# A change to a kernel

A Trainium2 kernel in raw Bass for eight cores. Each change is traced through the code before it is run; then its result is given, and at the end why.

## The inputs

From the reference program:

~~~python
kernel_name = 'mk_sandwich_d1_jaxref_2048_db4f90'
def setup_inputs(seed: int = 0):
    np.random.seed(seed)
    _w = jnp.asarray
    def _L0_attn_setup():
        import jax, jax.numpy as jnp
        import numpy as np
        N_HEADS = 32
        N_KV_HEADS = 8
        ROPE_THETA = 10000.0
        def _rope(x):
            B, S, H, D = x.shape
            inv_freq = 1.0 / ROPE_THETA ** (jnp.arange(0, D, 2, dtype=jnp.float32) / D)
            ang = jnp.arange(S, dtype=jnp.float32)[:, None] * inv_freq[None, :]
            cos = jnp.cos(ang)[None, :, None, :].astype(x.dtype)
            sin = jnp.sin(ang)[None, :, None, :].astype(x.dtype)
            x1 = x[..., 0::2]
            x2 = x[..., 1::2]
            r1 = x1 * cos - x2 * sin
            r2 = x1 * sin + x2 * cos
            return jnp.stack([r1, r2], axis=-1).reshape(B, S, H, D)
        key = jax.random.key(seed)
        ks = jax.random.split(key, 5)
        dim, kv_dim = (2048, 512)
        B, S = (2, 1024)
        s = 0.02
        return {'x': jax.random.normal(ks[0], (B, S, dim), dtype=jnp.float32), 'wq': jax.random.normal(ks[1], (dim, dim), dtype=jnp.float32) * s, 'wk': jax.random.normal(ks[2], (dim, kv_dim), dtype=jnp.float32) * s, 'wv': jax.random.normal(ks[3], (dim, kv_dim), dtype=jnp.float32) * s, 'wo': jax.random.normal(ks[4], (dim, dim), dtype=jnp.float32) * s}
    _L0_attn_in = _L0_attn_setup()
    def _L0_ffn_setup():
        import jax, jax.numpy as jnp
        import numpy as np
        @jax.custom_vjp
        def ste_sign(x):
            return jnp.sign(x)
        def _ste_fwd(x):
            return (jnp.sign(x), None)
        def _ste_bwd(_, g):
            return (g,)
        ste_sign.defvjp(_ste_fwd, _ste_bwd)
        D_MODEL = 2048
        D_HIDDEN = 8192
        key = jax.random.key(seed)
        k_x, k_up, k_dn = jax.random.split(key, 3)
        x = jax.random.normal(k_x, (2, 2048, D_MODEL), dtype=jnp.float32)
        up_weight = jax.random.normal(k_up, (D_HIDDEN, D_MODEL), dtype=jnp.float32) * 0.02
        down_weight = jax.random.normal(k_dn, (D_MODEL, D_HIDDEN), dtype=jnp.float32) * 0.02
        up_scale = jnp.ones((D_HIDDEN,), dtype=jnp.float32)
        down_scale = jnp.ones((D_MODEL,), dtype=jnp.float32)
        output_scale = jnp.ones((1,), dtype=jnp.float32)
        return {'x': x, 'up_weight': up_weight, 'down_weight': down_weight, 'up_scale': up_scale, 'down_scale': down_scale, 'output_scale': output_scale}
    _L0_ffn_in = _L0_ffn_setup()
    _d = {
        "L0_attn_x": _L0_attn_in["x"],
        "L0_attn_wq": _L0_attn_in["wq"],
        "L0_attn_wk": _L0_attn_in["wk"],
        "L0_attn_wv": _L0_attn_in["wv"],
        "L0_attn_wo": _L0_attn_in["wo"],
        "L0_ffn_up_weight": _L0_ffn_in["up_weight"],
        "L0_ffn_down_weight": _L0_ffn_in["down_weight"],
        "L0_ffn_up_scale": _L0_ffn_in["up_scale"],
        "L0_ffn_down_scale": _L0_ffn_in["down_scale"],
        "L0_ffn_output_scale": _L0_ffn_in["output_scale"],
    }
    _x0 = _d["L0_attn_x"]
    _d["L0_attn_x"] = jax.random.normal(jax.random.fold_in(jax.random.key(seed), 1), (2, 4096, 2048), dtype=_x0.dtype)
    del _x0
    return _d
~~~

## The kernel

This version passes the check below. Parts that the changes do not touch are left out, as marked.

~~~python
import numpy as np
from contextlib import ExitStack
import concourse.bass as bass
import concourse.mybir as mybir
from concourse.bass_utils import run_bass_kernel_spmd
F32 = mybir.dt.float32
BF16 = mybir.dt.bfloat16
AF = mybir.ActivationFunctionType
ALU = mybir.AluOpType
ENGINES = ("sync", "gpsimd", "tensor", "vector", "scalar")
KB = 1024
NT = 32
class Prog:
# ... lines 14 to 21 left out
    def sem(self, name):
        self.sems[name] = self.stack.enter_context(self.nc.semaphore(name))
        self.cnt[name] = 0
    def do(self, eng, fn, sig=None, inc=1):
# ... lines 26 to 31 left out
    def wait(self, eng, *toks):
        for tok in toks:
            if tok is None:
                continue
            sig, val = tok
            if val <= 0 or self.seen[eng].get(sig, 0) >= val:
                continue
            self.seen[eng][sig] = val
            self.buf[eng].append(("wait", sig, val))
    def now(self, sig):
        return (sig, self.cnt[sig])
    def v(self, fn):
        return self.do("vector", fn, "v")
    def s(self, fn):
        return self.do("scalar", fn, "s")
    def mm(self, out, lhsT, rhs, start, stop, sig=False):
        return self.do("tensor", lambda e: e.matmul(out, lhsT, rhs, start=start, stop=stop),
                       "t" if sig else None)
    def tr(self, out, in_, ident, sig=False):
        return self.do("tensor", lambda e: e.transpose(out, in_, ident), "t" if sig else None)
    def dma(self, eng, out, in_, sig):
        return self.do(eng, lambda e: e.dma_start(out=out, in_=in_), sig, 16)
    def flush(self):
        for eng in ENGINES:
# ... lines 56 to 68 left out
            {"sync": self.block.sync, "gpsimd": self.block.gpsimd, "tensor": self.block.tensor,
             "vector": self.block.vector, "scalar": self.block.scalar}[eng](body)
def build_nc():
# ... lines 72 to 79 stand in the diff
    ups = nc.dram_tensor("ups", [128, 64], F32, kind="ExternalInput")
    dns = nc.dram_tensor("dns", [1, 2048], F32, kind="ExternalInput")
    outsc = nc.dram_tensor("outsc", [1, 1], F32, kind="ExternalInput")
    csn = nc.dram_tensor("csn", [4096, 96], F32, kind="ExternalInput")
# ... lines 84 to 89 stand in the diff
    stack = ExitStack()
    with stack, nc.Block() as block:
        p = Prog(nc, block, stack)
# ... lines 93 to 99 stand in the diff
        epsb = at("epsb", 0.5, 1, F32)
        ebias = at("ebias", 0.5625, 1, F32)
        outs_sb = at("outs_sb", 0.625, 1, F32)
# ... lines 103 to 143 stand in the diff
        hid = [at("hida", Z + 48, 16 * 512, BF16), at("hidb", Z + 80, 16 * 512, BF16)]
        dacc = at("dacc", Z + 112, 8 * 2048, F32)
        sf_sb = at("sf_sb", Z + 176, 2048, F32)
        xr_lo = [at(f"xr_lo{i}", Z + kb, 2048, F32) for i, kb in enumerate((32, 40, 96, 104))]
        bst8 = at("bst8", 1.0625, 8 * 24, F32)
# ... lines 149 to 163 stand in the diff
            if t >= NT:
# ... lines 165 to 189 stand in the diff
        def ln_scalars(b, t_st):
            p.wait("vector", *t_st)
# ... lines 192 to 204 left out
        def front(t):
            if t >= NT:
                return
            b = t % 2
            p.wait("vector", t_x[t], bst_free[b])
            t_st = [p.v(lambda e, k=k: e.bn_stats(bst[b][:, k * 6:k * 6 + 6],
                                                  xb[b][:, k * 512:(k + 1) * 512])) for k in range(4)]
            ln_scalars(b, t_st)
            p.wait("scalar", t_x[t], xn_free[b])
            t_xn[t] = p.s(lambda e: e.activation(xn[b][:], xb[b][:], AF.Identity,
                                                 bias=mv[b][:, 4:5], scale=mv[b][:, 3:4]))
            bst_free[b] = t_xn[t]
# ... lines 217 to 223 stand in the diff
            b = t % 2
            own = t < 8
            toks = []
            for h in range(2):
                p.wait("tensor", t_xn[t], tp_free[h], t_id)
                t_tp = None
                for j in range(8):
                    ic = h * 8 + j
                    t_tp = p.tr(tpP[h][:, j * 128:(j + 1) * 128], xn[b][:, ic * 128:(ic + 1) * 128],
                                id_bf[:], sig=(j == 7))
                xn_free[b] = t_tp
# ... lines 235 to 393 stand in the diff
        ps2 = stack.enter_context(ExitStack())
        sc = [ps2.enter_context(nc.psum_tensor(f"sc{i}", [128, 1024], F32)) for i in range(3)]
# ... lines 396 to 402 stand in the diff
        t_pv = [None] * NS
        pv_free = [None]
        qt_used = {}
        now = [0]
        vec = [0.0]
        def s_mm(s):
            if s >= NS:
                return
            hf, pi, qs, k2 = steps[s]
            pp, j = pi // 4, pi % 4
            if k2 == 0 and qs == 0 and j == 0:
                for t in range(4 * hf, 4 * hf + 4):
# ... lines 415 to 421 stand in the diff
                    t_s[s] = p.mm(sc[s % 3][:, r * 512 + c * 256:r * 512 + c * 256 + 256],
                                  KT[64 * r:64 * r + 64, k0:k0 + 128],
                                  q_[64 * r:64 * r + 64, j * 512 + qs * 256:j * 512 + qs * 256 + 256],
                                  True, True, sig=(c == 1 and r == 1))
            qt_used[hf, pp] = t_s[s]
        def s_exp(s):
            if s >= NS:
                return
            p.wait("scalar", t_s[s], t_eb, t_pv[s - NE] if s >= NE else None)
            t_e[s] = p.s(lambda e: e.activation(ex[s % NE][:], sc[s % 3][:], AF.Exp,
                                                bias=ebias[:], scale=0.125))
        def s_pv(s):
            hf, pi, qs, k2 = steps[s]
            pp = pi // 4
            p.wait("tensor", t_e[s], t_ones, t_ones2)
            if k2 == 0:
# ... lines 438 to 444 stand in the diff
                        pv[:, r * 256:(r + 1) * 256], VT[:, o:o + 128],
# ... lines 446 to 449 left out
        t_ao = {}
        def s_norm(s):
            hf, pi, qs, k2 = steps[s]
# ... lines 453 to 470 stand in the diff
        def until(at_):
            while now[0] < at_ + 0.7:
                yield
        f_free = [None]
        t_wl = {}
        def load_blk(buf, dst, src, row, waits):
            t_wl[buf] = []
            for k in range(4):
                p.wait("gpsimd", *(waits[k] if waits else ()))
# ... lines 480 to 485 stand in the diff
            for ic in range(16):
# ... lines 487 to 519 stand in the diff
        xF_free = [None]
        yF_free = [None, None]
        bF_free = [None, None]
        xn2F_free = [None]
        t_x2T = [None] * 8
        t_n = [None] * 4
        def o_acc(t, q, grab):
# ... lines 527 to 529 left out
            p.wait("tensor", f_free[0])
            tk = None
            for ic in range(16):
                p.wait("tensor", t_wl["wf"][ic // 4], t_ao[0, ic])
                tk = p.mm(fP[:], aoT[0][:, ic * 512 + t * 128: ic * 512 + t * 128 + 128],
# ... lines 535 to 541 stand in the diff
            p.v(lambda e: e.tensor_copy(yF[b][:, q * 512:(q + 1) * 512], fP[:]))
            f_free[0] = p.v(lambda e: e.bn_stats(bst[b][:, q * 6:q * 6 + 6], fP[:]))
            yield from until(vec_busy(1.45))
        def o_scalars(b):
            p.wait("vector", p.now("v"))
# ... lines 547 to 554 left out
        def o_norm(t):
# ... lines 556 to 562 stand in the diff
            t_y = p.v(lambda e: e.tensor_scalar(y[:], y[:], mv[b][:, 3:4], mv[b][:, 4:5], ALU.mult, ALU.add))
            vec_busy(1.4)
# ... lines 565 to 580 left out
            vec_busy(2.8)
# ... lines 582 to 588 stand in the diff
            yield from until(vec_busy(1.5))
            t_n[t] = t_
        def o_turn(t):
            if t_n[t] is None or t_x2T[t] is not None:
                return
            for h in range(2):
                p.wait("tensor", t_n[t], f_free[0])
                t_tp = None
# ... lines 597 to 604 stand in the diff
                    bass.AP(xn2T[0], h * 8 * 512 + t * 128, [[16 * 512, 128], [512, 8], [1, 128]]),
# ... lines 606 to 623 stand in the diff
            load_panels(2, "wp2", [wo_free[0][3][0]])
            for t in (2, 3):
                while t_x2T[t] is None:
# ... lines 627 to 636 stand in the diff
            p.wait("gpsimd", *waits)
            for k in range(4):
                t_wp[q] = p.dma("gpsimd", wo_q[q][:, k * 2048:(k + 1) * 2048],
                                wo[q * 128:(q + 1) * 128, k * 2048:(k + 1) * 2048], sig)
# ... lines 641 to 643 left out
        fill = fills()
        for s in range(3):
            s_mm(s)
        s_exp(0)
# ... lines 648 to 653 stand in the diff
            s_exp(g + 3)
# ... lines 655 to 657 left out
                s_norm(g + 1)
# ... lines 659 to 665 stand in the diff
        ps3 = stack.enter_context(ExitStack())
# ... lines 667 to 669 left out
        t_xn2 = [None] * 8
# ... lines 671 to 679 left out
        def stage_w(n, k, sl, eng="sync"):
            src, row = (upw, (n // 8) * 4 + n % 8) if n % 8 < 4 else (dnw, (n // 8) * 4 + n % 8 - 4)
            p.wait(eng, stg_free[sl])
# ... lines 683 to 698 left out
        def wo_mm(t):
# ... lines 700 to 703 left out
            def one(q, ic):
                p.wait("tensor", *(t_wl["wf"] if q == 0 else [t_wp[q]]))
                p.wait("tensor", t_ao[1, ic])
# ... lines 707 to 721 left out
        def wo_ln(t):
# ... lines 723 to 747 left out
            p.wait("sync", t_xn2[t])
        def wo_turn(t):
            b = t % 2
            wT = woP[b].ap().bitcast(BF16)
            p.wait("tensor", t_xn2[t])
            for h in range(2):
# ... lines 754 to 760 left out
                p.wait("vector", t_tp)
# ... lines 762 to 766 left out
        p.wait("scalar", *att)
# ... lines 768 to 775 stand in the diff
        sign_w(0, 0, 0)
# ... lines 777 to 792 left out
        o_done = t_w[7][3]
# ... lines 794 to 797 left out
        t_da = {}
# ... lines 799 to 805 stand in the diff
        def up(n, hcl, s_):
            U = (n // 8) % 2
            hc = (n % 8) * 4 + hcl
            a = hc % 2
            tk = None
            p.wait("tensor", acc_free[U, a * 2 + s_])
            for ic in range(16):
                p.wait("tensor", t_sign[n, ic // 4])
                tk = p.mm(half[U][:, a * 1024 + s_ * 512: a * 1024 + (s_ + 1) * 512],
# ... lines 815 to 818 left out
            p.wait("vector", tk, t_ups, hid_free[s_])
# ... lines 820 to 824 left out
        def down(n, gr, i, j, bank=None):
# ... lines 826 to 828 left out
            if j == 0:
                p.wait("tensor", acc_free[hb, ib])
# ... lines 831 to 884 left out
        p.wait("tensor", *t_x2T[0:4])
# ... lines 886 to 888 left out
        p.wait("sync", t_x2T[7])
# ... lines 890 to 894 left out
        p.wait("tensor", *t_x2T[4:8])
# ... lines 896 to 899 left out
        for qt in range(4):
            U = qt % 2
# ... lines 902 to 953 left out
        p.wait("sync", p.now("so"))
# ... lines 955 to 957 left out
    order = []
    for pp in range(4):
# ... lines 960 to 966 left out
    csn = np.zeros((4096, 96), np.float32)
# ... lines 968 to 971 left out
def make_in_maps(L0_attn_x, L0_attn_wq, L0_attn_wk, L0_attn_wv, L0_attn_wo,
# ... lines 973 to 975 left out
    def rows(w):
        return np.ascontiguousarray(np.asarray(w).reshape(16, 128, 512).transpose(1, 0, 2)).reshape(128, 8192)
    wq_h = np.asarray(L0_attn_wq).reshape(2048, 32, 64)[:, heads].reshape(16, 128, 4, 512)
# ... lines 979 to 985 stand in the diff
        np.asarray(L0_ffn_down_weight).reshape(4, 512, 4, 16, 128).transpose(2, 0, 4, 3, 1)).reshape(2048, 8192)
    ups = np.ascontiguousarray(np.asarray(L0_ffn_up_scale).reshape(64, 128).T)
    in_maps = []
    for c in range(8):
# ... lines 990 to 996 stand in the diff
            "csn": _tables(qc),
# ... lines 998 to 1009 left out
~~~

## The check

Each version is built for the chip and then run in the instruction-level simulator with its race detector on. The run must end, and the outputs must be finite and agree with the reference within bounds. A version can fail by a data race, a semaphore race, a deadlock, NaN or inf, wrong values, a read of memory that it has not written, or a refusal by the build. The simulator fills memory that was never written with NaN and refuses most reads of bytes that still belong to an earlier tile. The race detector takes semaphore waits and drains, with what follows from them, as order. Queue order serves between TensorE's matmuls and transposes, except in the row-tile case below; on another engine it does not order a compute instruction's write after an earlier compute instruction's read, whatever the distance. It also counts as data races, when nothing orders them, two engines on one PSUM bank and 32-partition quadrant, reads included; two matmuls from different row tiles of one tiling mode into one bank and quadrant; and two Pool instructions in which different Q7 cores both read or both write the same 16 partitions, the cores being counted from each operand's start partition. A wait on an engine's compute instruction covers its earlier compute instructions. Most reads of SBUF or PSUM bytes last written under another tensor's name are refused, padding included.

## Change 1, to the kernel above

~~~diff
--- before.py
+++ after.py
@@ -72,8 +72,7 @@
     nc = bass.Bass("TRN2", target_bir_lowering=False)
     x = nc.dram_tensor("x", [4096, 2048], F32, kind="ExternalInput")
     wq = nc.dram_tensor("wq", [4 * 128, 8192], F32, kind="ExternalInput")
-    wk = nc.dram_tensor("wk", [128, 8192], F32, kind="ExternalInput")
-    wv = nc.dram_tensor("wv", [128, 8192], F32, kind="ExternalInput")
+    wkv = nc.dram_tensor("wkv", [2 * 128, 8192], F32, kind="ExternalInput")
     wo = nc.dram_tensor("wo", [4 * 128, 8192], F32, kind="ExternalInput")
     upw = nc.dram_tensor("upw", [2048, 8192], F32, kind="ExternalInput")
     dnw = nc.dram_tensor("dnw", [2048, 8192], F32, kind="ExternalInput")
@@ -84,6 +83,7 @@
     ident = nc.dram_tensor("ident", [128, 128], F32, kind="ExternalInput")
     out = nc.dram_tensor("out", [1024, 2048], F32, kind="ExternalOutput")
     xr2sp = nc.dram_tensor("xr2sp", [1024, 2048], F32, kind="Internal")
+    xsp = nc.dram_tensor("xsp", [24 * 128, 2048], BF16, kind="Internal")
     base = ((nc.sbuf_base + 63) // 64) * 64
     def at(name, kb, cols, dt, parts=128):
         return nc.alloc_sbuf_tensor_at(name, [parts, cols], dt, offset=base + int(kb * KB))
@@ -93,7 +93,7 @@
         for s in ("t", "v", "s", "x0", "x1", "cs0", "cs1", "cs2", "cs3", "cso", "c0", "c1", "g", "idl", "wql",
                   "wa0", "wa1", "wa2", "wa3", "wb0", "wb1", "wb2", "wb3", "wf0", "wf1", "wf2", "wf3",
                   "wp1", "wp2", "wp3", "sg0", "sg1", "sg2", "sg3",
-                  "xr0", "xr1", "xr2", "xr3", "sp0", "sp1", "sp2", "so"):
+                  "xr0", "xr1", "xr2", "xr3", "sp0", "sp1", "sp2", "so", "xs0", "xs1", "xs2", "rl0", "rl1"):
             p.sem(s)
         id_bf = at("id_bf", 0, 128, BF16)
         ups_sb = at("ups_sb", 0.25, 64, F32)
@@ -103,41 +103,43 @@
         bst = [at(f"bst{i}", 0.6875 + 0.125 * i, 24, F32) for i in range(2)]
         mv = [at(f"mv{i}", 0.9375 + 0.0625 * i, 8, F32) for i in range(2)]
         cs_own = at("cs_own", 1.0625, 8 * 96, F32)
-        kqF = at("kqF", 4.0625, 512, BF16)
-        Z = 5.125
+        Z = 4.125
         KT = at("KT", Z, 4 * 4096, BF16)
-        VT = at("VT", Z + 32, 32 * 768, BF16)
+        VT = at("VT", Z + 32, 4 * 32 * 192, BF16)
         xnT_own = at("xnT_own", Z + 80, 16 * 1024, BF16)
         aoT = [at(f"aoT{i}", Z + 128 + 16 * i, 16 * 512, BF16) for i in range(2)]
-        QTa = [at(f"QTa{i}", Z + 160 + 4 * i, 4 * 512, BF16) for i in range(2)]
-        QTb = [at(f"QTb{i}", Z + 168 + 4 * i, 4 * 512, BF16) for i in range(4)]
-        wstg = [at(f"wstg{i}", Z + 48 + 8 * i, 2048, F32) for i in range(4)]
-        wq0_sb = at("wq0_sb", Z + 64, 16 * 512, BF16)
-        wk_sb = at("wk_sb", Z + 112, 16 * 512, BF16)
-        wv_sb = at("wv_sb", Z + 128, 16 * 512, BF16)
-        xb = [at(f"xb{i}", Z + 144 + 8 * i, 2048, F32) for i in range(2)]
-        xn = [at(f"xn{i}", Z + 172 + 4 * i, 2048, BF16) for i in range(2)]
-        xnT_rg = [at(f"xnT_rg{i}", Z + 180 + 4 * i, 2048, BF16) for i in range(2)]
-        rpS = [at(f"rpS{i}", Z + 188 + 2 * i, 512, F32) for i in range(2)]
-        kqS = [at(f"kqS{i}", Z + 192 + i, 512, BF16) for i in range(4)]
-        cs_rg = [at(f"cs_rg{i}", Z + 196 + 0.375 * i, 96, F32) for i in range(4)]
+        QT = [[at(f"QT{h}{i}", Z + 160 + 8 * h + 4 * i, 4 * 512, BF16) for i in range(2)] for h in range(2)]
+        wstg = [at(f"wstg{i}", Z + kb, 2048, F32) for i, kb in enumerate((56, 64, 72, 184))]
+        wkv0 = at("wkv0", Z + 112, 16 * 512, BF16)
+        wq0 = [at(f"wq0_{i}", Z + 128 + 16 * i, 16 * 512, BF16) for i in range(2)]
+        xb = [at(f"xb{i}", Z + 16 + 8 * i, 2048, F32) for i in range(2)]
+        xn = [at(f"xn{i}", Z + 176 + 4 * i, 2048, BF16) for i in range(2)]
+        xnT_rg = [at(f"xnT_rg{i}", Z + 56 + 4 * i, 2048, BF16) for i in range(3)]
+        rpS = [at(f"rpS{i}", Z + 192 + 2 * i, 512, F32) for i in range(2)]
+        kS = [at(f"kS{i}", Z + 196 + 0.5 * i, 256, BF16) for i in range(2)]
+        qS = [at(f"qS{i}", Z + 197 + i, 512, BF16) for i in range(2)]
+        cs_rg = [at(f"cs_rg{i}", Z + 199 + 0.375 * i, 96, F32) for i in range(4)]
         wqA = at("wqA", Z + 112, 16 * 512, BF16)
-        wqB = at("wqB", Z + 144, 16 * 512, BF16)
+        W2 = at("W2", Z + 176, 16 * 512, BF16)
+        xnT_rl = [at(f"xnT_rl{i}", Z + 136 + 4 * i, 2048, BF16) for i in range(2)]
+        rpF = [at(f"rpF{i}", Z + 152 + 2 * i, 512, F32) for i in range(2)]
+        kqF = at("kqF", Z + 156, 512, BF16)
+        kF = at("kF", Z + 157, 256, BF16)
+        cs_f = [at(f"cs_f{i}", Z + 158 + 0.375 * i, 96, F32) for i in range(2)]
         NE = 4
-        ex = [at(f"ex{i}", Z + 184 + 2 * i, 1024, BF16) for i in range(NE)]
-        nsA = at("nsA", Z + 192, 512, F32)
-        den = at("den", Z + 196, 256, F32)
-        rpF = [at(f"rpF{i}", Z + 198 + 2 * i, 512, F32) for i in range(2)]
+        ex = [at(f"ex{i}", Z + 192 + 2 * i, 1024, BF16) for i in range(NE)]
+        nsA = at("nsA", Z + 200, 512, F32)
+        den = at("den", Z + 202, 256, F32)
         wo0 = at("wo0", Z + 80, 16 * 512, BF16)
         xn2T = [at("xn2Ta", Z + 96, 16 * 512, BF16), at("xn2Tb", Z + 32, 16 * 512, BF16)]
         yF = [at(f"yF{i}", Z + 112 + 8 * i, 2048, F32) for i in range(2)]
-        xresF = at("xresF", 1.0625, 1024, F32)
-        xn2F = at("xn2F", Z + 198, 2048, BF16)
+        xn2F = at("xn2F", Z + 160, 2048, BF16)
+        xresF = at("xresF", Z + 164, 1024, F32)
         wo_q = [wo0, at("wo1", Z + 112, 16 * 512, BF16), at("wo2", Z + 128, 16 * 512, BF16),
-                at("wo3", Z + 160, 16 * 512, BF16)]
+                at("wo3", Z + 176, 16 * 512, BF16)]
         yb = [at(f"yb{i}", Z + 8 * i, 2048, F32) for i in range(2)]
-        xres = [at(f"xres{i}", Z + 184 + 8 * i, 2048, F32) for i in range(2)]
-        xn2 = [at(f"xn2_{i}", Z + 176 + 4 * i, 2048, BF16) for i in range(2)]
+        xres = [at("xres0", Z + 160, 2048, F32), at("xres1", Z + 192, 2048, F32)]
+        xn2 = [at(f"xn2_{i}", Z + 168 + 4 * i, 2048, BF16) for i in range(2)]
         pan = [at("pan0", Z + 16, 16 * 512, BF16), at("pan1", Z, 16 * 512, BF16)]
         stg_kb = [64, 72, 184, 192]
         stg = [at(f"stg{i}", Z + stg_kb[i], 2048, F32) for i in range(4)]
@@ -149,15 +151,15 @@
         mv8 = at("mv8", 2.0, 8 * 8, F32)
         ps0 = stack.enter_context(ExitStack())
         tpP = [ps0.enter_context(nc.psum_tensor(f"tpP{i}", [128, 1024], BF16)) for i in range(2)]
-        kP = [ps0.enter_context(nc.psum_tensor(f"kP{i}", [128, 512], F32)) for i in range(2)]
-        vP = [ps0.enter_context(nc.psum_tensor(f"vP{i}", [128, 512], F32)) for i in range(2)]
-        qP = ps0.enter_context(nc.psum_tensor("qP", [128, 512], F32))
+        kvP = [ps0.enter_context(nc.psum_tensor(f"kvP{i}", [128, 512], F32)) for i in range(2)]
+        qP = [ps0.enter_context(nc.psum_tensor(f"qP{i}", [128, 512], F32)) for i in range(2)]
         ktP = ps0.enter_context(nc.psum_tensor("ktP", [128, 512], BF16))
+        qtP = ps0.enter_context(nc.psum_tensor("qtP", [128, 512], BF16))
         t_eb = p.v(lambda e: e.memset(ebias[:], -20.0))
         t_eps = p.v(lambda e: e.memset(epsb[:], 1e-5))
         t_id = p.dma("gpsimd", id_bf[:], ident[:], "idl")
         t_ones = p.do("gpsimd", lambda e: e.memset(
-            bass.AP(VT, 64, [[32 * 768, 128], [192, 40], [1, 64]]), 1.0), "g")
+            bass.AP(VT, 64, [[32 * 768, 128], [192, 64], [1, 64]]), 1.0), "g")
         t_x = [None] * NT
         xb_free = [None, None]
         def load_x(t):
@@ -165,25 +167,21 @@
                 return
             p.wait("sync", xb_free[t % 2])
             t_x[t] = p.dma("sync", xb[t % 2][:], x[t * 128:(t + 1) * 128, :], "x%d" % (t % 2))
-        stg_use = [None] * 4
-        def load_w(src, k):
-            p.wait("sync", stg_use[k])
-            return p.dma("sync", wstg[k][:], src[:, k * 2048:(k + 1) * 2048], "sg%d" % k)
-        def cast_w(dst, k, t_l):
-            eng = "vector" if k % 2 == 0 else "scalar"
+        def load_w(k):
+            return p.dma("sync", wstg[k][:], wkv[0:128, k * 2048:(k + 1) * 2048], "sg%d" % k)
+        def cast_w(k, t_l, eng):
             p.wait(eng, t_l)
-            if k % 2 == 0:
-                tok = p.v(lambda e: e.tensor_copy(dst[:, k * 2048:(k + 1) * 2048], wstg[k][:]))
-            else:
-                tok = p.s(lambda e: e.copy(dst[:, k * 2048:(k + 1) * 2048], wstg[k][:]))
-            stg_use[k] = tok
-            return tok
+            d = wkv0[:, k * 2048:(k + 1) * 2048]
+            if eng == "scalar":
+                return p.s(lambda e: e.copy(d, wstg[k][:]))
+            return p.v(lambda e: e.tensor_copy(d, wstg[k][:]))
         load_x(0)
         t_cso = p.dma("scalar", cs_own[:].rearrange("p (t c) -> p t c", c=96),
                       csn.ap()[0:1024, :].rearrange("(t p) c -> p t c", p=128), "cso")
         t_ups = p.dma("scalar", ups_sb[:], ups[:], "c0")
-        l_wk = [load_w(wk, k) for k in range(4)]
+        l_w = [load_w(k) for k in range(2)]
         load_x(1)
+        l_w += [load_w(k) for k in range(2, 4)]
         bst_free = [None, None]
         t_xn = [None] * NT
         xn_free = [None, None]
@@ -217,7 +215,8 @@
             xb_free[b] = t_xn[t]
         tp_free = [None, None]
         t_ev = [None] * NT
-        rg_free = [None, None]
+        rg_free = [None] * 3
+        t_xs = [None] * NT
         def turn(t):
             if t >= NT:
                 return
@@ -235,159 +234,149 @@
                 if own:
                     dst = bass.AP(xnT_own, h * 8 * 1024 + t * 128, [[16 * 1024, 128], [1024, 8], [1, 128]])
                 else:
-                    dst = xnT_rg[b][:, h * 1024:(h + 1) * 1024].rearrange("p (i c) -> p i c", c=128)
-                p.wait("scalar", t_tp, None if own else rg_free[b])
+                    dst = xnT_rg[t % 3][:, h * 1024:(h + 1) * 1024].rearrange("p (i c) -> p i c", c=128)
+                p.wait("scalar", t_tp)
+                if not own:
+                    p.wait("scalar", rg_free[t % 3], t_xs[t - 3], *t_w0)
                 tp_free[h] = p.s(lambda e, h=h, dst=dst: e.copy(
                     dst, tpP[h][:].rearrange("p (i c) -> p i c", c=128)))
                 toks.append(tp_free[h])
             t_ev[t] = toks
+        def spill(t):
+            if 8 <= t < NT:
+                p.wait("sync", *t_ev[t])
+                t_xs[t] = p.dma("sync", xsp[(t - 8) * 128:(t - 7) * 128, :], xnT_rg[t % 3][:], "xs%d" % (t % 3))
         cs_free = [None] * 4
         rp_free = [None]
-        kq_free = [None] * 4
-        kqF_free = [None]
-        def rope(src, cs, cso, dst, dst_free, rp, t_src, t_cs):
+        def rope(src, n, cs, cso, dst, dst_free, rp, t_src, t_cs):
             row = cs.shape[1]
-            cosA = bass.AP(cs, cso, [[row, 128], [0, 8], [1, 32], [0, 2]])
-            sinA = bass.AP(cs, cso + 32, [[row, 128], [0, 8], [2, 32], [1, 2]])
-            swap = bass.AP(src, 1, [[512, 128], [64, 8], [2, 32], [-1, 2]])
+            h = n // 64
+            cosA = bass.AP(cs, cso, [[row, 128], [0, h], [1, 32], [0, 2]])
+            sinA = bass.AP(cs, cso + 32, [[row, 128], [0, h], [2, 32], [1, 2]])
+            col = src[1]
+            swap = bass.AP(src[0], col + 1, [[512, 128], [64, h], [2, 32], [-1, 2]])
             p.wait("vector", t_src, t_cs, rp_free[0])
-            p.v(lambda e: e.tensor_tensor(rp[0][:].rearrange("p (h f q) -> p h f q", h=8, q=2),
-                                          src[:].rearrange("p (h f q) -> p h f q", h=8, q=2), cosA, ALU.mult))
-            t_b = p.v(lambda e: e.tensor_tensor(rp[1][:].rearrange("p (h f q) -> p h f q", h=8, q=2),
+            p.v(lambda e: e.tensor_tensor(rp[0][:, 0:n].rearrange("p (h f q) -> p h f q", h=h, q=2),
+                                          src[0][:, col:col + n].rearrange("p (h f q) -> p h f q", h=h, q=2),
+                                          cosA, ALU.mult))
+            t_b = p.v(lambda e: e.tensor_tensor(rp[1][:, 0:n].rearrange("p (h f q) -> p h f q", h=h, q=2),
                                                 swap, sinA, ALU.mult))
             p.wait("vector", t_b, dst_free)
-            rp_free[0] = p.v(lambda e: e.tensor_add(dst[:], rp[0][:], rp[1][:]))
+            rp_free[0] = p.v(lambda e: e.tensor_add(dst[:, 0:n], rp[0][:, 0:n], rp[1][:, 0:n]))
             return t_b, rp_free[0]
-        t_k = [None] * NT
-        t_v = [None] * NT
+        def flip(src, n, dst, t_src, pool, pool_free):
+            p.wait("tensor", t_src, pool_free)
+            t_f = None
+            for j in range(n // 128):
+                t_f = p.tr(pool[:, j * 128:(j + 1) * 128], src[:, j * 128:(j + 1) * 128], id_bf[:],
+                           sig=(j == n // 128 - 1))
+            p.wait("vector", t_f)
+            return t_f, p.v(lambda e: e.tensor_copy(dst, pool[:, 0:n].rearrange("p (j c) -> p j c", c=128)))
+        def kt_dst(blk, t):
+            return bass.AP(KT, blk * 8192 + t * 128, [[4 * 4096, 128], [4096, 2], [1, 128]])
+        def vt_dst(blk, t):
+            return bass.AP(VT, blk * 12288 + t * 192, [[32 * 768, 128], [6144, 2], [128, 2], [1, 64]])
+        def qt_dst(b, t):
+            return bass.AP(QT[t // 4][b % 2], (t % 4) * 128, [[4 * 512, 128], [512, 4], [1, 128]])
+        t_kv = [None] * NT
         t_rk = [None] * NT
-        k_free = [None, None]
-        v_free = [None, None]
+        kv_free = [[None, None], [None, None]]
+        kS_free = [None, None]
         kt_free = [None]
         t_csr = [None] * NT
+        t_kt = [None, None]
+        t_vt = [None, None]
         def xnT_of(t, ic):
             if t < 8:
                 return xnT_own[:, ic * 1024 + t * 128: ic * 1024 + t * 128 + 128]
-            return xnT_rg[t % 2][:, ic * 128:(ic + 1) * 128]
-        def k_mm(t):
+            return xnT_rg[t % 3][:, ic * 128:(ic + 1) * 128]
+        def kv_mm(t):
             b = t % 2
-            p.wait("tensor", k_free[b])
+            p.wait("tensor", *kv_free[b])
             for ic in range(16):
-                p.wait("tensor", t_ev[t][ic // 8], t_wk[ic // 4])
-                t_k[t] = p.mm(kP[b][:], xnT_of(t, ic), wk_sb[:, ic * 512:(ic + 1) * 512],
-                              ic == 0, ic == 15, sig=(ic == 15))
-        def v_mm(t):
+                p.wait("tensor", t_ev[t][ic // 8], t_w0[ic // 4])
+                t_kv[t] = p.mm(kvP[b][:], xnT_of(t, ic), wkv0[:, ic * 512:(ic + 1) * 512],
+                               ic == 0, ic == 15, sig=(ic == 15))
+            rg_free[t % 3] = t_kv[t]
+        def kv_out(t):
             b = t % 2
-            p.wait("tensor", v_free[b])
-            for ic in range(16):
-                p.wait("tensor", t_wv[ic // 4])
-                t_v[t] = p.mm(vP[b][:], xnT_of(t, ic), wv_sb[:, ic * 512:(ic + 1) * 512],
-                              ic == 0, ic == 15, sig=(ic == 15))
-            rg_free[b] = t_v[t]
-        def v_ev(t):
-            b = t % 2
-            p.wait("scalar", t_v[t])
-            if t >= 10:
-                p.wait("scalar", *stg_use)
-            if t >= 21:
-                p.wait("scalar", t_q0[7])
-            v_free[b] = p.s(lambda e: e.copy(
-                bass.AP(VT, t * 768, [[32 * 768, 128], [192, 4], [128, 2], [1, 64]]),
-                vP[b][:].rearrange("p (g a c) -> p g a c", g=4, a=2)))
-        def k_rope(t):
             if t < 8:
-                t_b, t_rk[t] = rope(kP[t % 2], cs_own, t * 96, kqS[t % 2], kq_free[t % 2], rpS, t_k[t], t_cso)
+                t_b, t_rk[t] = rope((kvP[b], 0), 256, cs_own, t * 96, kS[b], kS_free[b], rpS, t_kv[t], t_cso)
             else:
-                t_b, t_rk[t] = rope(kP[t % 2], cs_rg[t % 4], 0, kqS[t % 2], kq_free[t % 2], rpS, t_k[t], t_csr[t])
+                t_b, t_rk[t] = rope((kvP[b], 0), 256, cs_rg[t % 4], 0, kS[b], kS_free[b], rpS, t_kv[t], t_csr[t])
                 cs_free[t % 4] = t_b
-            k_free[t % 2] = t_b
+            t_vt[0] = p.v(lambda e: e.tensor_copy(
+                vt_dst(0, t), kvP[b][:, 256:512].rearrange("p (g a c) -> p g a c", g=2, a=2)))
+            kv_free[b] = [t_b, t_vt[0]]
         def load_cs(t):
             if t < 8 or t >= NT:
                 return
             p.wait("sync", cs_free[t % 4])
             t_csr[t] = p.dma("sync", cs_rg[t % 4][:], csn[t * 128:(t + 1) * 128, :], "cs%d" % (t % 4))
-        def flip(src, dst_aps, t_src, pool, pool_free):
-            p.wait("tensor", t_src, pool_free)
-            t_f = None
-            for j in range(4):
-                t_f = p.tr(pool[:, j * 128:(j + 1) * 128], src[:, j * 128:(j + 1) * 128], id_bf[:], sig=(j == 3))
-            p.wait("vector", t_f)
-            return t_f, p.v(lambda e: e.tensor_copy(
-                dst_aps, pool[:, 0:512].rearrange("p (j c) -> p j c", c=128)))
         def k_flip(t):
-            kq_free[t % 2], kt_free[0] = flip(
-                kqS[t % 2], bass.AP(KT, t * 128, [[4 * 4096, 128], [4096, 4], [1, 128]]), t_rk[t], ktP, kt_free[0])
-        t_q0 = [None] * 8
-        t_rq0 = [None] * 8
-        q_free = [None]
+            kS_free[t % 2], kt_free[0] = flip(kS[t % 2], 256, kt_dst(0, t), t_rk[t], ktP, kt_free[0])
+            t_kt[0] = kt_free[0]
+        t_q0 = [None] * 16
+        t_rq0 = [None] * 16
+        q_free = [None, None]
+        qS_free = [None, None]
+        qt_free = [None]
         t_qt = {}
-        def qt_dst(b, t):
-            q_ = QTa[b % 2] if t < 4 else QTb[b]
-            return bass.AP(q_, (t % 4) * 128, [[4 * 512, 128], [512, 4], [1, 128]])
-        def q0_mm(t):
-            p.wait("tensor", t_wq0, q_free[0])
+        def q0_mm(i):
+            b, t = i // 8, i % 8
+            p.wait("tensor", t_wq0[b], q_free[i % 2])
             for ic in range(16):
-                t_q0[t] = p.mm(qP[:], xnT_own[:, ic * 1024 + t * 128: ic * 1024 + t * 128 + 128],
-                               wq0_sb[:, ic * 512:(ic + 1) * 512], ic == 0, ic == 15, sig=(ic == 15))
-        def q0_rope(t):
-            q_free[0], t_rq0[t] = rope(qP, cs_own, t * 96, kqS[2 + t % 2], kq_free[2 + t % 2], rpS, t_q0[t], t_cso)
-        def q0_flip(t):
-            kq_free[2 + t % 2], kt_free[0] = flip(kqS[2 + t % 2], qt_dst(0, t), t_rq0[t], ktP, kt_free[0])
-            t_qt[0, t] = kt_free[0]
+                t_q0[i] = p.mm(qP[i % 2][:], xnT_own[:, ic * 1024 + t * 128: ic * 1024 + t * 128 + 128],
+                               wq0[b][:, ic * 512:(ic + 1) * 512], ic == 0, ic == 15, sig=(ic == 15))
+        def q0_rope(i):
+            q_free[i % 2], t_rq0[i] = rope((qP[i % 2], 0), 512, cs_own, (i % 8) * 96, qS[i % 2], qS_free[i % 2],
+                                           rpS, t_q0[i], t_cso)
+        def q0_flip(i):
+            qS_free[i % 2], qt_free[0] = flip(qS[i % 2], 512, qt_dst(i // 8, i % 8), t_rq0[i], qtP, qt_free[0])
+            t_qt[i // 8, i % 8] = qt_free[0]
+        for t in range(8, 12):
+            load_cs(t)
+        t_wq0 = []
+        for b in range(2):
+            for k in range(4):
+                tok = p.dma("gpsimd", wq0[b][:, k * 2048:(k + 1) * 2048],
+                            wq[b * 128:(b + 1) * 128, k * 2048:(k + 1) * 2048], "wql")
+            t_wq0.append(tok)
+            if b == 0:
+                p.wait("gpsimd", tok)
         front(0)
-        t_wk = [cast_w(wk_sb, k, l_wk[k]) for k in range(4)]
+        load_x(2)
         turn(0)
-        load_x(2)
-        l_wv = [load_w(wv, k) for k in range(4)]
+        t_w0 = [cast_w(k, l_w[k], ("vector", "scalar")[k % 2]) for k in range(4)]
         front(1)
         load_x(3)
-        for t in range(8, 12):
-            load_cs(t)
-        k_mm(0)
-        turn(1)
-        k_rope(0)
-        front(2)
-        k_mm(1)
-        k_flip(0)
-        turn(2)
-        k_rope(1)
-        k_mm(2)
-        k_flip(1)
-        t_wv = [cast_w(wv_sb, k, l_wv[k]) for k in range(4)]
-        k_rope(2)
-        load_x(4)
-        front(3)
-        turn(3)
-        for t in range(2):
-            v_mm(t)
-            v_ev(t)
-        load_x(5)
-        p.wait("gpsimd", *stg_use)
-        for k in range(4):
-            t_wq0 = p.dma("gpsimd", wq0_sb[:, k * 2048:(k + 1) * 2048], wq[0:128, k * 2048:(k + 1) * 2048], "wql")
-        for t in range(2, NT):
+        qi = 0
+        for t in range(NT):
             front(t + 2)
             load_x(t + 4)
-            if t >= 3:
+            if t == 0:
+                kv_mm(0)
+                turn(1)
+            else:
                 turn(t + 1)
-                k_mm(t)
-            if t >= 3:
+                kv_mm(t)
+            spill(t + 1)
+            if t >= 1:
                 k_flip(t - 1)
-            if 9 <= t < 17:
-                q0_flip(t - 9)
-            v_mm(t)
-            if t >= 3:
-                k_rope(t)
-            if t >= 8:
-                load_cs(t + 4)
-            v_ev(t)
-            if 8 <= t < 16:
-                q0_mm(t - 8)
-                q0_rope(t - 8)
+            if qi >= 1:
+                q0_flip(qi - 1)
+            kv_out(t)
+            load_cs(t + 4 if t >= 8 else 0)
+            if t >= 8 and qi < 16 and t % 3 != 2:
+                q0_mm(qi)
+                q0_rope(qi)
+                qi += 1
         k_flip(NT - 1)
-        p.wait("gpsimd", t_q0[7])
+        if qi == 16 and (1, 7) not in t_qt:
+            q0_flip(15)
+        p.wait("gpsimd", p.now("s"), p.now("t"), p.now("xs0"), p.now("xs1"), p.now("xs2"))
         t_ones2 = p.do("gpsimd", lambda e: e.memset(
-            bass.AP(VT, 40 * 192 + 64, [[32 * 768, 128], [192, 88], [1, 64]]), 1.0), "g")
+            bass.AP(VT, 64 * 192 + 64, [[32 * 768, 128], [192, 64], [1, 64]]), 1.0), "g")
         stage1 = (p.now("v"), p.now("s"), p.now("t"))
         p.wait("tensor", *stage1)
         ps0.close()
@@ -396,7 +385,8 @@
         pv = ps2.enter_context(nc.psum_tensor("pv", [128, 512], F32))
         fP = ps2.enter_context(nc.psum_tensor("fP", [128, 512], F32))
         fT = fP.ap().bitcast(BF16)
-        steps = [(hf, pi, qs, k2) for hf in range(2) for pi in range(16) for qs in range(2) for k2 in range(16)]
+        steps = [(hf, pi, qs, k2) for blk in range(2) for hf in range(2) for pi in range(8 * blk, 8 * blk + 8)
+                 for qs in range(2) for k2 in range(16)]
         NS = len(steps)
         t_s = [None] * NS
         t_e = [None] * NS
@@ -415,7 +405,8 @@
                     p.wait("tensor", t_qt[pp, t])
             if s >= 3:
                 p.wait("tensor", t_e[s - 3])
-            q_ = QTa[pp % 2] if hf == 0 else QTb[pp]
+                p.wait("tensor", t_kt[pp // 2], t_vt[pp // 2])
+            q_ = QT[hf][pp % 2]
             for c in range(2):
                 for r in range(2):
                     k0 = pp * 4096 + (2 * k2 + c) * 128
@@ -438,7 +429,7 @@
                 p.wait("tensor", pv_free[0])
             for c in range(2):
                 for r in range(2):
-                    o = (2 * k2 + c) * 768 + pp * 192 + 64 * r
+                    o = pp * 6144 + (2 * k2 + c) * 192 + 64 * r
                     first = k2 == 0 and c == 0
                     last = k2 == 15 and c == 1
                     t_pv[s] = p.do("tensor", lambda e, o=o, r=r, c=c, first=first, last=last: e.matmul(
@@ -453,18 +444,28 @@
             p.wait("vector", t_pv[s], ns_free[0])
             t_a = p.v(lambda e: e.tensor_copy(nsA[:], pv[:]))
             pv_free[0] = t_a
+            vec_busy(0.8)
+            behind.append(s_divide(t_a, hf, pi, qs))
+        def s_divide(t_a, hf, pi, qs):
+            yield
             p.wait("vector", t_a)
             p.v(lambda e: e.tensor_copy(den[0:64, :], nsA[64:128, 0:256]))
             t_d = p.v(lambda e: e.tensor_copy(den[64:128, :], nsA[0:64, 256:512]))
+            vec_busy(0.7)
+            yield
             p.wait("vector", t_d)
             t_r = p.v(lambda e: e.reciprocal(den[:], den[:]))
+            vec_busy(1.8)
+            yield
+            yield
             p.wait("vector", t_r)
             lo = pi * 512 + qs * 256
             p.v(lambda e: e.tensor_tensor(aoT[hf][0:64, lo:lo + 256], nsA[0:64, 0:256], den[0:64, :], ALU.mult))
             ns_free[0] = p.v(lambda e: e.tensor_tensor(
                 aoT[hf][64:128, lo:lo + 256], nsA[64:128, 256:512], den[64:128, :], ALU.mult))
             t_ao[hf, pi] = ns_free[0]
-            vec[0] = max(vec[0], now[0]) + 4.2
+            vec_busy(0.8)
+        behind = []
         def vec_busy(us):
             vec[0] = max(vec[0], now[0] + 0.5) + us
             return vec[0]
@@ -480,6 +481,10 @@
                 t_wl[buf].append(p.dma("gpsimd", dst[:, k * 2048:(k + 1) * 2048],
                                        src[row * 128:(row + 1) * 128, k * 2048:(k + 1) * 2048],
                                        "%s%d" % (buf, k)))
+        kqF_free = [None]
+        kF_free = [None]
+        h_free = [None, None]
+        cf_free = [None, None]
         def q_tile(b, t, buf, w_sb):
             p.wait("tensor", f_free[0])
             tk = None
@@ -487,33 +492,91 @@
                 p.wait("tensor", t_wl[buf][ic // 4])
                 tk = p.mm(fP[:], xnT_own[:, ic * 1024 + t * 128: ic * 1024 + t * 128 + 128],
                           w_sb[:, ic * 512:(ic + 1) * 512], ic == 0, ic == 15, sig=(ic == 15))
-                yield
-            t_b, t_r = rope(fP, cs_own, t * 96, kqF, kqF_free[0], rpF, tk, t_cso)
+                yield 1
+            t_b, t_r = rope((fP, 0), 512, cs_own, t * 96, kqF, kqF_free[0], rpF, tk, t_cso)
             yield from until(vec_busy(2.1))
-            if t < 4 and b >= 2:
-                yield from until(128 * (b - 1))
-                p.wait("vector", qt_used[0, b - 2])
-            kqF_free[0], f_free[0] = flip(kqF, qt_dst(b, t), t_r, fT, t_b)
+            yield from until(256 * (t // 4) + 128 * (b - 1))
+            p.wait("vector", qt_used[t // 4, b - 2])
+            kqF_free[0], f_free[0] = flip(kqF, 512, qt_dst(b, t), t_r, fT, t_b)
             t_qt[b, t] = f_free[0]
+            print('q',b,t,now[0],end='; ')
             yield from until(vec_busy(0.5))
             return tk
+        def kv_fill():
+            rl_free = [None, None]
+            t_rl = [None] * NT
+            t_cf = [None] * NT
+            s1 = (p.now("t"), p.now("v"), p.now("s"))
+            def reload(t):
+                if t >= NT:
+                    return
+                p.wait("sync", *s1)
+                p.wait("sync", cf_free[t % 2])
+                t_cf[t] = p.dma("sync", cs_f[t % 2][:], csn[t * 128:(t + 1) * 128, :], "cs%d" % (t % 2))
+                if t >= 8:
+                    p.wait("sync", rl_free[t % 2], t_xs[t])
+                    t_rl[t] = p.dma("sync", xnT_rl[t % 2][:], xsp[(t - 8) * 128:(t - 7) * 128, :],
+                                    "rl%d" % (t % 2))
+            p.wait("vector", *[p.now("xs%d" % k) for k in range(3)])
+            load_blk("wb", W2, wkv, 1, [s1] * 4)
+            load_blk("wa", wqA, wq, 2, [s1] * 4)
+            reload(0)
+            reload(1)
+            reload(8)
+            reload(9)
+            yield from until(12)
+            tv = None
+            for t in range(NT):
+                a = t % 2
+                for part, hb in ((0, a), (1, 1 - a)):
+                    p.wait("tensor", h_free[hb], t_rl[t], f_free[0])
+                    tk = None
+                    for ic in range(16):
+                        p.wait("tensor", t_wl["wb"][ic // 4])
+                        lhs = (xnT_own[:, ic * 1024 + t * 128: ic * 1024 + t * 128 + 128] if t < 8
+                               else xnT_rl[a][:, ic * 128:(ic + 1) * 128])
+                        tk = p.mm(fP[:, hb * 256:(hb + 1) * 256], lhs,
+                                  W2[:, ic * 512 + part * 256:ic * 512 + part * 256 + 256],
+                                  ic == 0, ic == 15, sig=(ic == 15))
+                        yield 0.5
+                    if part == 0:
+                        cf_free[a], t_r = rope((fP, hb * 256), 256, cs_f[a], 0, kF, kF_free[0], rpF, tk, t_cf[t])
+                        rdy = vec_busy(1.3)
+                    else:
+                        if t >= 8:
+                            rl_free[a] = tk
+                        p.wait("vector", tk)
+                        t_vt[1] = h_free[hb] = p.v(lambda e, t=t, hb=hb: e.tensor_copy(
+                            vt_dst(1, t), fP[:, hb * 256:(hb + 1) * 256].rearrange(
+                                "p (g a c) -> p g a c", g=2, a=2)))
+                        rv = vec_busy(0.5)
+                print('kv',t,now[0],end=';')
+                if t + 2 < 8 or t + 2 >= 10:
+                    reload(t + 2)
+                yield from until(rdy)
+                kF_free[0], h_free[a] = flip(kF, 256, kt_dst(1, t), t_r, fT[:, a * 512:(a + 1) * 512], cf_free[a])
+                t_kt[1] = h_free[a]
+                yield 0.25
+                vec_busy(0.4)
+                yield from until(rv)
+            kv_done[0] = tk
+            print('kv end',now[0])
+            f_free[0] = h_free[0]
+            p.wait("tensor", h_free[1])
+        kv_done = [None]
         def q_fill():
-            s1 = [(p.now("t"), p.now("v"), p.now("s"))] * 4
-            load_blk("wa", wqA, wq, 1, s1)
-            load_blk("wb", wqB, wq, 2, s1)
-            yield from until(16)
-            for t in range(0, 4):
-                tk = yield from q_tile(1, t, "wa", wqA)
-            load_blk("wa", wqA, wq, 3, [(tk,)] * 4)
-            for t in (4, 0, 1, 2, 3, 5, 6):
-                yield from q_tile(2, t, "wb", wqB)
+            yield from kv_fill()
+            load_blk("wb", W2, wq, 3, [(kv_done[0],)] * 4)
             for t in range(0, 8):
-                tk = yield from q_tile(3, t, "wa", wqA)
-            load_blk("wa", wqA, wq, 1, [(tk,)] * 4)
-            yield from q_tile(2, 7, "wb", wqB)
-            for t in range(4, 8):
-                tk = yield from q_tile(1, t, "wa", wqA)
+                yield from q_tile(2, t, "wa", wqA)
+            for t in range(0, 8):
+                tk = yield from q_tile(3, t, "wb", W2)
             wo_free[0] = [(tk,)] * 4
+            load_blk("wf", wo0, wo, 0, wo_free[0])
+            load_panels(3, "wp3", [tk])
+            t_qdone[0] = p.now("v")
+            yield from until(768)
+        t_qdone = [None]
         wo_free = [None]
         t_x2 = [None] * 8
         t_sp = [None] * 8
@@ -535,7 +598,7 @@
                           wo0[:, ic * 512:(ic + 1) * 512], ic == 0, ic == 15, sig=(ic == 15 or (grab and ic % 4 == 3)))
                 if grab and ic % 4 == 3:
                     wo_free[0][ic // 4] = (tk,)
-                yield
+                yield 1
             while t >= 2 and t_n[t - 2] is None:
                 yield
             p.wait("vector", tk, yF_free[b], bF_free[b], t_sp[t - 2] if t >= 2 else None)
@@ -556,7 +619,7 @@
             b = t % 2
             y = yF[b]
             def load_xh(c):
-                p.wait("sync", xF_free[0], t_xn[NT - 1], t_qt[1, 7])
+                p.wait("sync", xF_free[0], t_xn[NT - 1], qt_used[0, 3])
                 return p.dma("sync", xresF[:], x[t * 128:(t + 1) * 128, c * 1024:(c + 1) * 1024], "x0")
             t_xr = load_xh(0)
             yield from o_scalars(b)
@@ -582,7 +645,7 @@
             yield from o_scalars(b)
             while t >= 1 and t_x2T[t - 1] is None:
                 yield
-            p.wait("vector", xn2F_free[0])
+            p.wait("vector", xn2F_free[0], qt_used[0, 2])
             t_ = p.v(lambda e: e.tensor_scalar(xn2F[:], y[:], mv[b][:, 3:4], mv[b][:, 4:5], ALU.mult, ALU.add))
             bF_free[b] = t_
             yF_free[b] = t_
@@ -597,8 +660,8 @@
                 for j in range(8):
                     t_tp = p.tr(fT[:, j * 128:(j + 1) * 128], xn2F[:, (h * 8 + j) * 128:(h * 8 + j + 1) * 128],
                                 id_bf[:], sig=(j == 7))
-                    if j == 3:
-                        yield
+                    if j % 4 == 3:
+                        yield 1
                 xn2F_free[0] = t_tp
                 p.wait("vector", t_tp)
                 f_free[0] = p.v(lambda e, h=h: e.tensor_copy(
@@ -606,18 +669,16 @@
                     fT[:, 0:1024].rearrange("p (i c) -> p i c", c=128)))
                 yield from until(vec_busy(1.0))
             t_x2T[t] = f_free[0]
-        behind = []
+            print('x2T',t,now[0],end='; ')
         def o_fill():
             for a in (0, 2):
                 for q in range(4):
-                    load_blk("wf", wo0, wo, q, wo_free[0])
-                    if a == 2 and q == 2:
-                        load_panels(3, "wp3", [qt_used[1, 1]])
-                    if a == 0 and q == 0:
-                        yield from until(now[0] + 14)
+                    if a or q:
+                        load_blk("wf", wo0, wo, q, wo_free[0])
                     wo_free[0] = [None] * 4
                     for t in (a, a + 1):
                         yield from o_acc(t, q, t == a + 1)
+                        print("acc",t,q,now[0])
                         if q == 3:
                             behind.append(o_norm(t))
             load_blk("wf", wo0, wo, 0, wo_free[0])
@@ -627,10 +688,16 @@
                     yield
                     yield from o_turn(t)
             load_panels(1, "wp1", [t_n[2], t_n[3], t_sp[2], t_sp[3]])
+        credit = [0.0]
         def step():
-            next(fill, None)
+            credit[0] = min(credit[0] + 1.5, 2.0)
+            while credit[0] > 0:
+                c = next(fill, None)
+                if c is None:
+                    break
+                credit[0] -= c
             for g in list(behind):
-                if next(g, 1):
+                if next(g, 1) == 1:
                     behind.remove(g)
         t_wp = [None] * 4
         def load_panels(q, sig, waits):
@@ -648,6 +715,9 @@
         s_exp(1)
         for g in range(0, NS, 2):
             now[0] = g
+            while g + 4 >= NS // 2 and kv_done[0] is None:
+                now[0] += 1
+                step()
             s_mm(g + 3)
             s_mm(g + 4)
             s_exp(g + 2)
@@ -659,7 +729,7 @@
             step()
             now[0] = g + 1
             step()
-        while t_x2T[3] is None:
+        while t_x2T[3] is None or behind:
             now[0] += 1
             step()
         ps2.close()
@@ -768,8 +838,9 @@
         p.wait("vector", *att)
         stage_w(0, 0, 0)
         stage_w(0, 1, 1)
+        p.wait("sync", t_x2T[3], xF_free[0])
         load_res(4)
-        p.wait("sync", t_ao[1, 15], xn2F_free[0])
+        p.wait("sync", t_ao[1, 15])
         load_res(5)
         wo_mm(4)
         wo_ln(4)
@@ -799,7 +870,7 @@
         t_bn = {}
         xr_tok = {}
         hid_free = [None, None]
-        p.wait("sync", t_sp[6], t_sp[7], t_xn2[6], t_xn2[7])
+        p.wait("sync", o_done, t_sp[6], t_sp[7], t_xn2[6], t_xn2[7])
         p.wait("scalar", t_x2[6], t_x2[7])
         load_panel(1)
         t_outs = p.dma("sync", outs_sb[:], bass.AP(outsc, 0, [[0, 128], [1, 1]]), "c1")
@@ -979,7 +1050,9 @@
     wq_h = np.ascontiguousarray(wq_h.transpose(2, 1, 0, 3)).reshape(512, 8192)
     wo_h = np.asarray(L0_attn_wo).reshape(32, 64, 2048)[heads].reshape(16, 128, 4, 512)
     wo_h = np.ascontiguousarray(wo_h.transpose(2, 1, 0, 3)).reshape(512, 8192)
-    wk_h, wv_h = rows(L0_attn_wk), rows(L0_attn_wv)
+    wkv_h = np.concatenate([rows(np.concatenate([np.asarray(L0_attn_wk)[:, 256 * h:256 * h + 256],
+                                                 np.asarray(L0_attn_wv)[:, 256 * h:256 * h + 256]], axis=1))
+                            for h in range(2)])
     upl = np.ascontiguousarray(
         np.asarray(L0_ffn_up_weight).reshape(16, 512, 16, 128).transpose(0, 3, 2, 1)).reshape(2048, 8192)
     dnl = np.ascontiguousarray(
@@ -990,7 +1063,7 @@
         b, qc = c // 4, c % 4
         in_maps.append({
             "x": np.ascontiguousarray(np.roll(np.asarray(L0_attn_x[b]), -qc * 1024, axis=0)),
-            "wq": wq_h, "wk": wk_h, "wv": wv_h, "wo": wo_h,
+            "wq": wq_h, "wkv": wkv_h, "wo": wo_h,
             "upw": upl, "dnw": dnl, "ups": ups,
             "dns": np.asarray(L0_ffn_down_scale).reshape(1, 2048),
             "outsc": np.asarray(L0_ffn_output_scale).reshape(1, 1),
~~~

### Trace

1. Hunks in order.
   - Inputs: `wk`, `wv` become `wkv`; a DRAM scratch `xsp` is added.
   - Semaphores: `xs0..2`, `rl0`, `rl1` are added.
   - SBUF: Z falls to 4.125, the VT layout becomes 4 x 32 x 192, `xb` moves to Z+16, `xnT_rg` gets three slots at Z+56, and `QT`, `W2`, `xnT_rl`, `rpF`, `kqF`, `kF`, `cs_f`, `xresF`, `xn2F` are placed anew.
   - PSUM, first stage: `kvP` x2, `qP` x2, `ktP`, `qtP`.
   - First stage code: K and V for heads of block 0 only, Q for blocks 0 and 1, `spill` of transposed x to `xsp`.
   - Attention: steps ordered by block; `s_norm` split through `behind`.
   - Fill: `kv_fill` computes K and V of block 1 in the two halves of `fP`; `q_fill`, `o_fill` and the credits in `step` change.
   - Tail: extra sync waits; host-side `wkv_h`.

2. Low SBUF. `cs_own` starts at 1.0625 and takes 8*96*4 = 3072 bytes, ending at 4.0625. Z = 4.125 clears it. KT is 32 KiB, VT is 4*32*192*2 = 48 KiB and ends at Z+80, where `xnT_own` begins.

3. Do the first-stage buffers hit live halves of KT and VT? Block 0 of KT is columns 0..8191, Z..Z+16, and `xb` occupies Z+16..Z+32. Block 0 of VT is 12288 elements, 24 KiB, Z+32..Z+56; `xnT_rg` occupies Z+56..Z+68. `kt_dst(0, t)` and `vt_dst(0, t)` stay below. The first memset covers 64 groups of 192, exactly 12288 elements. The second starts at 64*192+64 and waits on s, t and all three xs semaphores. These regions are disjoint.

4. `xnT_rg` lies over `wstg` 0 and 1. For t = 8 the eviction has `p.wait("scalar", rg_free[t % 3], t_xs[t - 3], *t_w0)`, so the casts that read `wstg` are complete. For t = 11, slot 2, it waits `t_xs[8]` and `rg_free[2]` from kv_mm(8). Slot reuse is covered at t = 31 in the same way, by `t_xs[28]`.

5. `spill` issues on sync after `*t_ev[t]`. Increments of one xs semaphore come from t, t+3, and so on, each later one behind the wait on the earlier through the scalar eviction. `reload` waits `t_xs[t]` before it reads the DRAM rows. The reads of `xsp` follow their writes.

6. `wql`: four DMAs reach 64, gpsimd waits for 64, four more reach 128. A wait for 64 cannot be met by the second group.

7. Fill buffers against `aoT`. `aoT[0]` pi 0..7 covers Z+128..Z+136, and `xnT_rl` is at Z+136..Z+144. `aoT[1]` pi 0..7 covers Z+144..Z+152, and `rpF`, `kqF`, `kF`, `cs_f` lie in Z+152..Z+160. The block 1 columns of `aoT[0]` are written from step 512, those of `aoT[1]` from 768. Does the fill finish in time? One K/V tile has 32 yields of 0.5. A step that starts with credit 2.0 takes four and later ones three, so 11 steps plus the wait for `rv` give 12. 32 tiles from step 13 end near 400 to 410 with some vector delay. A q tile takes about 16 or 17 steps, so `t_qt[2, 0..3]` exist near 477, before `s_mm(512)` at g = 508. Sixteen q tiles end near 680, below 768. The estimate leaves margin.

8. `QT` reuse. b = 2, t < 4 waits until 128 and on `qt_used[0, 0]`; steps 0..127 are pp 0, hf 0. b = 3, t >= 4 waits until 512 with `qt_used[1, 1]`, whose last step is 511. The formula matches the new order.

9. Now `kv_fill` on PSUM. `fP` is `[128, 512]` F32: 2048 bytes, all of one bank. Tile t = 0 has a = 0 and `for part, hb in ((0, a), (1, 1 - a))`. Part 0 waits `h_free[0]` and `f_free[0]`, both None, and TensorE writes columns 0..255, with a signal at ic == 15. Then `rope((fP, hb * 256), 256, ...)` waits that signal on vector and issues two `tensor_tensor` instructions that read columns 0..255 of the bank.

10. Part 1 of the same tile goes to hb = 1. Its waits are `p.wait("tensor", h_free[hb], t_rl[t], f_free[0])`: `h_free[1]` is None, `t_rl[0]` is None, `f_free[0]` is None. It then writes columns 256..511 of the same bank across all four quadrants. Is the rope ordered before these matmuls? Its token is `cf_free[a]`, and TensorE waits for that only at `flip(..., cf_free[a])`, after all 16 matmuls of part 1. Could an attention wait between fill yields supply the order? TensorE waits `t_e[...]`, a scalar token whose chain does not include this rope. `pv_free[0]` is a vector token, but `s_norm` runs once in 16 steps, so not between every rope and part 1. In tile 0 both parts span about eleven steps from step 13. A norm within them orders at most the matmuls after the next pv start, and the first matmuls of part 1 follow part 0 at once.

11. A middle tile, t = 9: a = 1. Part 0 goes to half 1 and waits `h_free[1]`, the V copy of tile 8. Part 1 goes to half 0 and waits `h_free[0]`, from tile 8. The rope of tile 9 again reads half 1 while matmuls write half 0. The last tile, 31, is alike. The transpose into `fT[:, a * 512...]` is in the same bank too, and the V copy of half 1-a is an unfenced vector read beside it: `flip` waits `cf_free[a]`, which precedes that copy on vector.

12. Does splitting by columns make this legal? The Trainium skill's PSUM page says that two engines on one bank and quadrant collide even at disjoint columns, reads included. The check counts the same as a data race. The tensor writes and vector reads are 128 partitions wide, so every quadrant is shared.

13. Remaining places: has_written is not what breaks here, since each half's group is closed before the other opens. `W2` is reloaded behind `kv_done[0]`, and `wo3` over it behind the last q token. The prints only run at build time. `xn2F` over `QT00` and `QT01` at Z+160..Z+164 is not part of `QT01`, since `QT00` takes exactly 4 KiB; its waits name `qt_used[0, 2]`. `xresF` over `QT01` waits `qt_used[0, 3]`.

14. Weighing: the earlier stages show no fault in the printed lines. The first K/V tile of `kv_fill` has vector reading bank `fP` with TensorE writing its other half, and no wait between them. It repeats for 32 tiles and does not depend on timing luck for the detector. The forecast is a PSUM bank conflict.

Verdict before the run: it fails with a data race (chance of passing: 4 in 100).

### Result

The version failed with a data race.

~~~text
RaceCondition: Single-core race (core 0)
WRITE(cs_f0_95) without proper synchronization with prior op WRITE(cs_f0_95) that updates cs0 to 112, but this WRITE only waited on cs0 >= 96. Both are SDMA packets (numbered per (queue, engine) ring, over the whole run, in the order their producers registered them): prior is packets on HWDGE queue of SP (qSPDynamicHW) engines 0,1,2,3,4,5,6,7,8,9,10,11,12,13,14,15 (#84 on engine 0); current is packets on HWDGE queue of SP (qSPDynamicHW) engines 0,1,2,3,4,5,6,7,8,9,10,11,12,13,14,15 (#86 on engine 0): same ring (engine 0), but no packet from #84 up to (not including) #86 carries DMB or WB, and  [cut]
Prior Instruction I-322 :  SP DMACopy out=[dt.float32@cs_f0_95_set:[[96, 128], [1, 96]]] in=[dt.float32@csn_set:[[96, 128], [1, 96]]] queue=qSPDynamicHW mode=Copy oob_is_err=True cce_op=AluOpType.bypass single_packet=False ant_dge_precooked=True  update:S[cs0]+=16
Current Instruction I-324 :  SP DMACopy out=[dt.float32@cs_f0_95_set:[[96, 128], [1, 96]]] in=[dt.float32@csn_set+98304:[[96, 128], [1, 96]]] queue=qSPDynamicHW mode=Copy oob_is_err=True cce_op=AluOpType.bypass single_packet=False ant_dge_precooked=True  update:S[cs0]+=16
~~~

## Trying a fix

The message names two SP DMAs into `cs_f0`. The earlier one takes `cs0` to 112; the later, at `csn+98304`, waited only for 96. Since 98304 = 8 * 128 * 96, the later one is tile 8. First-stage tables 8, 12, ..., 28 leave `cs0` at 96, `reload(0)` adds 16, and `reload(8)` then overwrites the same slot with `cf_free[0]` still None. The prologue's `reload(8)` is at fault, and `reload(9)` repeats it on `cs_f1`. The loop skips both tiles, so they would also rope with the tables of tiles 6 and 7. Each reload must follow its slot's last rope, which calling `reload(t + 2)` for every tile supplies. The message is cut. Steps 10 to 12 name a separate hazard on bank `fP`; both halves need one chain of waits through `f_free[0]`.

~~~diff
--- before.py
+++ after.py
@@ -523,6 +523,4 @@
             reload(0)
             reload(1)
-            reload(8)
-            reload(9)
             yield from until(12)
             tv = None
@@ -542,4 +540,5 @@
                     if part == 0:
                         cf_free[a], t_r = rope((fP, hb * 256), 256, cs_f[a], 0, kF, kF_free[0], rpF, tk, t_cf[t])
+                        f_free[0] = cf_free[a]
                         rdy = vec_busy(1.3)
                     else:
@@ -547,14 +546,13 @@
                             rl_free[a] = tk
                         p.wait("vector", tk)
-                        t_vt[1] = h_free[hb] = p.v(lambda e, t=t, hb=hb: e.tensor_copy(
+                        t_vt[1] = h_free[hb] = f_free[0] = p.v(lambda e, t=t, hb=hb: e.tensor_copy(
                             vt_dst(1, t), fP[:, hb * 256:(hb + 1) * 256].rearrange(
                                 "p (g a c) -> p g a c", g=2, a=2)))
                         rv = vec_busy(0.5)
                 print('kv',t,now[0],end=';')
-                if t + 2 < 8 or t + 2 >= 10:
-                    reload(t + 2)
+                reload(t + 2)
                 yield from until(rdy)
-                kF_free[0], h_free[a] = flip(kF, 256, kt_dst(1, t), t_r, fT[:, a * 512:(a + 1) * 512], cf_free[a])
-                t_kt[1] = h_free[a]
+                kF_free[0], h_free[a] = flip(kF, 256, kt_dst(1, t), t_r, fT[:, a * 512:(a + 1) * 512], f_free[0])
+                t_kt[1] = f_free[0] = h_free[a]
                 yield 0.25
                 vec_busy(0.4)
~~~

Each table load now follows the rope that read its slot, and that rope waited for the slot's previous load. On `fP`, part 1 waits for the rope, the transposes for the V copy, and the next tile for the K copy. All these tokens are already emitted, so no wait cycle arises, and no address or build-time yield changes. The remaining risk is a later fault in the attention fill or the tail, where staging lines are left out; a pass is more likely than not. Chance of passing: 70 in 100.

The patched version failed with a data race.

~~~text
RaceCondition: Single-core race (core 0)
WRITE(xresF_109) without proper synchronization with prior op WRITE(xresF_109) that updates x0 to 288, but this WRITE only waited on x0 >= 272. Both are SDMA packets (numbered per (queue, engine) ring, over the whole run, in the order their producers registered them): prior is packets on HWDGE queue of SP (qSPDynamicHW) engines 0,1,2,3,4,5,6,7,8,9,10,11,12,13,14,15 (#141 on engine 0); current is packets on HWDGE queue of SP (qSPDynamicHW) engines 0,1,2,3,4,5,6,7,8,9,10,11,12,13,14,15 (#142 on engine 0): same ring (engine 0), but no packet from #141 up to (not including) #142 carries DMB or WB, [cut]
[cut]
~~~

### A second try, on top of the first

The first fault is gone: the run passes the `cs0` writes and reaches `xresF`, where another one shows. Sixteen even tiles bring `x0` to 256. The load `load_xh(0)` of tile 0 makes it 272 and that of its second half 288. The next write waited only for 272, so it is likely the first load of `o_norm(1)`, entered while `o_norm(0)` had yet to use its second half; the loop between them is left out and the message is cut. `xF_free[0]` then names only the use of the first half. The change's `credit` runs the fill up to 1.5 times as fast, so `behind` holds both generators. The shared buffer must pass only after its owner ends. Waiting for `t_n[t - 1]` supplies this; tiles 2 and 3 need it too.

~~~diff
--- before.py
+++ after.py
@@ -620,4 +620,6 @@
                 p.wait("sync", xF_free[0], t_xn[NT - 1], qt_used[0, 3])
                 return p.dma("sync", xresF[:], x[t * 128:(t + 1) * 128, c * 1024:(c + 1) * 1024], "x0")
+            while t >= 1 and t_n[t - 1] is None:
+                yield
             t_xr = load_xh(0)
             yield from o_scalars(b)
~~~

When `t_n[t - 1]` is set, both halves of the earlier tile have been used, so `xF_free[0]` covers the last load. No new cycle arises at build time, since `o_norm` already waits later for `t_x2T[t - 1]`, which itself needs `t_n[t - 1]`. The wait delays the norms and may lengthen the loop after the last step. Other overlaps in the faster fill or in the left-out tail remain the main risk. Chance of passing: 77 in 100.

The patched version passed the check.

The run confirms the order on `cs_f` and `xresF` to the check; it was not run on a chip, and the `fP` hunks were not tested alone. The patch cures both faults, giving up the early load of `xnT_rl` for tiles 8 and 9 and the `fP` overlap. Waiting for all of `o_norm` is more than `xresF` needs. `credit` as trigger is a guess over left-out lines. "tiles 2 and 3 need it too" holds for 3: `o_acc(3, ...)` already waits for `t_n[1]` before `o_norm(2)`.

## Why change 1 failed

The deciding rule, that two DMAs into the same bytes need a completion wait between them even on one queue, is in the message and on the Trainium skill's DMA page. Before the change `cs_rg` had four slots, and `load_cs` filled each ahead only once before its rope set `cs_free`.

The same rule decides the second fault: a guard token set by the use of an earlier load does not cover a later load still in flight. The `o_norm` guard had the same form before; likely only the pacing of the generators kept two tiles apart.

A chip would be harmed: the code itself leaves tiles 8 and 9 with wrong tables (not run).

The trace in hindsight. Right kind of failure, wrong cause: step 14 decided on "a PSUM bank conflict", and the message names two SP DMAs into `cs_f0`.

Step 5 looked at `reload` only for `xsp`, and step 7 placed `cs_f` without following its two slots through the four opening calls. Step 13 checked `xresF` against the buffer it replaces, `QT01`, but not against its own next load.

The `fP` conflict of steps 9 to 12 stands by the code and the PSUM skill page, but no run stopped there. The patched version orders TensorE's reuse of that bank in the `kv_fill` loop through `f_free[0]`. The results do not settle the timing estimates of step 7.

To carry over. When one reload helper feeds several rings and is called ahead for non-consecutive tiles, list slot and guard token for every call of each ring: a guard still `None` on a slot's second fill orders nothing, and a table preloaded early may be overwritten before its tile. Where generators share one buffer, check also that the guard names the last load's use when their pace changes.
